# A change to a kernel

A Trainium2 kernel in raw Bass. Each change is traced through the code before it is run; then its result is given, and at the end why.

## The inputs

The reference program's inputs, by name, type and shape:

~~~text
L0_attn_x: float32 [8, 1024, 128]
L0_attn_qkv_w: float32 [128, 384]
L0_attn_qkv_b: float32 [384]
L0_attn_gate_w: float32 [128, 128]
L0_attn_gate_b: float32 [128]
L0_attn_ln_g: float32 [128]
L0_attn_ln_b: float32 [128]
L0_ffn_router_w: float32 [8, 128]
L0_ffn_router_b: float32 [8]
L0_ffn_temperature: float32 [1]
L0_ffn_wg: float32 [8, 128, 256]
L0_ffn_wp: float32 [8, 128, 256]
L0_ffn_wo: float32 [8, 256, 128]
~~~

## The kernel

This version passes the check below. Parts that the changes do not touch are left out, as marked.

~~~python
from contextlib import ExitStack
import concourse.bass as bass
from concourse import mybir
F32 = mybir.dt.float32
F32R = mybir.dt.float32r
BF16 = mybir.dt.bfloat16
I32 = mybir.dt.int32
U32 = mybir.dt.uint32
ALU = mybir.AluOpType
ACT = mybir.ActivationFunctionType
AX_X = mybir.AxisListType.X
LN_EPS = 1e-5
DEN_EPS = 1e-6
# ... lines 14 to 17 left out
def sparse_block_kernel(nc, x, qkv_w, qkv_b, gate_w, gate_b, ln_g, ln_b,
                        router_w, router_b, temperature, wg, wp, wo, out):
    P = nc.NUM_PARTITIONS
    B, T, D = x.shape
    E, _, FF = wg.shape
    C = T // P
    NT = B * C
    G = 4
    GW = G * P
    NG = NT // G
    GB = C // G
    D1 = D + 1
# ... lines 30 to 33 left out
    W = 2 * P
# ... lines 35 to 38 left out
    NE = PAIRS + SINGLES
    MIXED = NE - FULL
    NB = 19
# ... lines 42 to 47 left out
    BASE, Z = slice(0, D), slice(D, 2 * D)
    GATE_UP, TOKEN, GATE_LOW, SLOT_UP = range(2 * D, 2 * D + 4)
    ROW_UP, ROW = 2 * D + 2, 2 * D + 4
# ... lines 51 to 53 left out
    W_EXPERT = DOWN.stop
# ... lines 55 to 62 left out
    def width(n):
        return 1 + (listed(n) < PAIRS)
    def tiles_before(n):
        return sum(width(m) for m in range(n))
# ... lines 67 to 70 left out
    GONE_LAST, GONE_BUT_LAST = gone_after(NE - 1), gone_after(NE - 1 - NB)
    assert all((gone_after(n), gone_after(n - NB)) == (GONE_LAST, GONE_BUT_LAST) for n in range(NE - AHEAD, NE))
    with ExitStack() as ctx:
# ... lines 74 to 79 left out
        rows = sb("rows", [P, NT, ROW])
        with ExitStack() as late:
            def last_use(name, shape, dt=F32):
                return late.enter_context(nc.sbuf_tensor(name, shape, dt))
            with nc.sbuf_tensor("w_plain", [P, 2, 4 * FF], F32) as w_plain:
                pass
            w_now = last_use("w_now", [P, 2, 4 * FF], F32R)
            lead_row = last_use("lead_row", [P, LEAD, 2, ROW])
            with nc.sbuf_tensor("xT_plain", [P, 2, W], F32) as xT_plain:
                pass
            xT_high = last_use("xT_high", [P, 2, W], F32R)
        with nc.sbuf_tensor("z_split", [P, NT, P], F32R) as z_split:
            pass
        zT = sb("zT", [P, NT, P])
        ident = sb("ident", [P, P])
# ... lines 95 to 98 left out
        with nc.sbuf_tensor("w_high", [P, 4 * D], F32R) as w_high:
            pass
        w_raw = sb("w_raw", [P, 4 * D])
        w_in = sb("w_in", [P, 4 * D])
        with nc.sbuf_tensor("w_low", [P, 4 * D], F32R) as w_low:
            pass
        w_sum = sb("w_sum", [P, 4 * D])
        bias_row = sb("bias_row", [P, 4 * D])
# ... lines 107 to 109 left out
        rw_raw = sb("rw_raw", [E, D])
# ... lines 111 to 118 left out
        w_lv = sb("w_lv", [P, E + D])
        with nc.sbuf_tensor("w_split", [P, E, W_EXPERT], F32R) as w_split:
            pass
        with nc.sbuf_tensor("w_first", [P, E * W_EXPERT - NT * LV], F32), nc.sbuf_tensor("lv", [P, NT, LV], F32) as lv:
# ... lines 123 to 216 left out
        with ExitStack() as early:
# ... lines 218 to 228 left out
            state = first("state", [P, C, D1])
            den = first("den", [P, G])
            rden = first("rden", [P, G])
        xT_low = sb("xT_low", [P, 2, W], F32R)
        relu = sb("relu", [P, 2, FB * W])
        hT = sb("hT", [P, 3, FB, W])
        w_whole = sb("w_whole", [P, E, 2 * FF])
        psum = ctx.enter_context(nc.psum_tensor("psum", [P, 8, 512], F32))
# ... lines 237 to 241 left out
        (stat_step, var_ready, sqrt_out, scale_ready, z_act, z_dve, z_pool, zT_ready, zT_act, zT_dve, base_done) = steps(
            "stat_step var_ready sqrt_out scale_ready z_act z_dve z_pool zT_ready zT_act zT_dve base_done")
        lv_ready = [sem(f"lv_ready{g}") for g in range(NG)]
        (v_biased, w_lv_ready, lv_act, lv_dve) = steps("v_biased w_lv_ready lv_act lv_dve")
        ew_loaded = [sem(f"ew_loaded{e}") for e in range(E)]
        (route_dve, route_act, route_pe) = steps("route_dve route_act route_pe")
        (projections_rounded, projections_divided, z_rounded, z_divided) = steps(
            "projections_rounded projections_divided z_rounded z_divided")
        (g_ready, k_ready, q_ready, th_done, kg_done, ek_done, eq_done, kp_done, qp_done) = steps(
            "g_ready k_ready q_ready th_done kg_done ek_done eq_done kp_done qp_done")
        (a_ready, a_masked, kt_ready, kt_saved, s_ready, s_saved, o_ready, den_step, row_done,
         o_chunk, chunk_step) = steps(
            "a_ready a_masked kt_ready kt_saved s_ready s_saved o_ready den_step row_done "
            "o_chunk chunk_step")
        (whole_loaded, w_rounded, w_divided, class_counted, pack_ready, gate_step, gates_summed, gates_inverted) = steps(
            "whole_loaded w_rounded w_divided class_counted pack_ready gate_step gates_summed gates_inverted")
        row_in = [sem(f"row_in{q}") for q in range(NB)]
        row_out = [sem(f"row_out{q}") for q in range(NB)]
        (row_turned, xT_rounded, xT_ready, w_copied, g_up, u_up, relu_done, h_done, wo_done,
         y_saved, landed) = steps(
            "row_turned xT_rounded xT_ready w_copied g_up u_up relu_done h_done wo_done y_saved landed")
        WQ, WK, WG, WV = (slice(i * D, (i + 1) * D) for i in range(4))
        REST = slice(0, 3 * D)
# ... lines 265 to 269 left out
        assert all(n > FREED_BY[e] for n, e in SPLIT_AFTER.items()) and FREED_BY[E - 1] == NG - 1
        BLOCKS = [(0, C), (C, 2 * C)] + [(t0, t0 + 2 * C) for t0 in range(2 * C, NT, 2 * C)]
# ... lines 272 to 282 left out
        assert all(sorted(sum(lines, ())) == list(range(NG)) for lines in (
# ... lines 284 to 292 left out
        PLACED_STEP = CLASS_STEP + 2
        SLOTS_STEP = PLACED_STEP + 3
        WIDE_STEP = SLOTS_STEP + 9
        TABLES_STEP = WIDE_STEP + 46
        ROUTE_BANK = 2
        COUNT = slice(K * NT, K * NT + K2)
# ... lines 299 to 304 stand in the diff
        def z_high(n):
            return group(n % 2, z_split)
        def z_low(n):
            return group(n, z_split)
        def bank_q(n):
            return 1 if n <= EARLY else 2
        PE_COL_MAX, PE_COL_SPREAD, PE_COL_SUM = 1, 2, 3
        PE_COUNTS = PE_COL_SUM + SINKHORN_ITERS
        PE_CLASSES = PE_COUNTS + 1
        PE_SLOTS = PE_CLASSES + 1
        PE_WIDE = PE_SLOTS + 1
        def states_before(n):
# ... lines 317 to 322 stand in the diff
            at = 2 * ((n - LEAD) % NB)
            return rows[:, at:at + 2, :]
        def pack_reader(engine):
            packs = {}
            def expert(a, i):
                at = listed(a * NE + i)
                k = a * NPACK + at // PACK
                if k not in packs:
                    _, (packs[k],) = nc.values_load_multi_w_load_instructions(
                        packed_no[:, k:k + 1], engines=[engine], min_val=0, max_val=E ** PACK - 1, bass_reorder=False,
                        skip_runtime_bounds_check_because="eight class numbers below 8 in base 8")
                return (packs[k] >> (3 * (at % PACK))) & (E - 1)
            return expert
        block = ctx.enter_context(nc.Block())
        @block.sync
        def _(sp):
            for b in range(B):
                sp.dma_start(rows[:, b * C:(b + 1) * C, BASE], x_view[b]).then_inc(x_in[b], 16)
            def load_expert(e):
                sp.dma_start(w_expert[:, e, LOW][:, 0:FF], wg[e]).then_inc(ew_loaded[e], 16)
                sp.dma_start(w_expert[:, e, LOW][:, FF:2 * FF], wp[e]).then_inc(ew_loaded[e], 16)
                sp.dma_start(w_expert[:, e, DOWN].rearrange("p (b d) -> p b d", b=FB),
                             wo[e].rearrange("(b p) d -> p b d", p=P)).then_inc(ew_loaded[e], 16)
            load_expert(0)
            sp.wait_ge(const_ready, NCONST)
            sp.dma_start(by_lower.rearrange("(n p) r -> p n r", p=P),
                         blank[:].unsqueeze(1).to_broadcast([P, 2 * (NBLOCK + 1), ROW])).then_inc(lower_cleared, 16)
            sp.dma_start(by_upper.rearrange("(n p) r -> p n r", p=P),
                         blank[:, 0:ROW_UP].unsqueeze(1).to_broadcast([P, 2 * (NBLOCK + 1), ROW_UP])).then_inc(upper_cleared, 16)
            def load_row(n, source, columns):
                q, tiles = n % NB, width(n)
                if n >= NB:
                    sp.wait_ge(row_out[q], gone_after(n - NB))
                first = sp.value_load(row_tile[:, n // NE, listed(n):listed(n) + 1], min_val=0, max_val=2 * NBLOCK)
                if n == 0:
                    sp.wait_ge(q_ready, NG - 1)
                if n < LEAD:
                    sp.wait_ge(scattered, sp.value_load(lead_need[:, n:n + 1], min_val=16 * SOON, max_val=16 * NT))
                if n == LEAD:
                    sp.wait_ge(scattered, 16 * NT)
                if NE <= n < NE + FULL:
                    most = sp.value_load(need_no[:, n - NE:n - NE + 1], min_val=1, max_val=NE - AHEAD)
                    last = sp.value_load(need_last[:, n - NE:n - NE + 1], min_val=GONE_BUT_LAST, max_val=GONE_LAST)
                    sp.wait_ge(landed, most)
                    for m in range(NE - AHEAD, NE):
                        sp.wait_ge(row_out[m % NB], last)
                if n == NE + FULL:
                    sp.wait_ge(landed, NE - AHEAD)
                    for m in range(NE - AHEAD, NE):
                        sp.wait_ge(row_out[m % NB], GONE_LAST)
                sp.dma_start(row(n)[:, 0:tiles, 0:columns],
                             source.rearrange("(t p) r -> p t r", p=P)[:, bass.ds(first, tiles), :]).then_inc(row_in[q], 16)
            for e in range(1, E - 1):
                sp.wait_ge(o_ready, FREED_BY[e] + 1)
                load_expert(e)
            sp.wait_ge(route_dve, TABLES_STEP)
            for n in range(LEAD):
# ... lines 380 to 386 stand in the diff
                if n == FRONT + 2:
                    load_expert(E - 1)
                load_row(n, by_lower, ROW)
            for n in range(NE, 2 * NE):
                load_row(n, by_upper, ROW_UP)
            for n in range(2 * NE - NB, 2 * NE):
                sp.wait_ge(row_out[n % NB], gone_after(n))
        @block.gpsimd
        def _(pool):
            pool.memset(ones[:], 1.0).then_inc(const_ready, 1)
            pool.memset(ident[:], 0.0).then_inc(const_ready, 1)
# ... lines 398 to 401 left out
            pool.memset(tile_h[:], float(W)).then_inc(const_ready, 1)
# ... lines 403 to 409 left out
            count_up(rows[:, :, TOKEN].bitcast(U32), [[P, NT]], 0, 1)
# ... lines 411 to 413 left out
            pool.affine_select(out=ident[:], in_=ident[:], compare_op=ALU.not_equal, fill=1.0, base=0,
# ... lines 415 to 433 left out
            def normalise(g):
                pool.wait_ge(scale_ready, block_of[g] + 1)
                for t in range(g * G, (g + 1) * G):
                    last = pool.tensor_scalar(rows[:, t, Z], rows[:, t, BASE], rs[:, 1, t:t + 1], z_off[:, t:t + 1],
                                              ALU.mult, ALU.add)
                last.then_inc(z_pool, 1)
# ... lines 440 to 478 left out
            for n in range(NG):
                for t in range(n * G, (n + 1) * G):
                    last = pool.tensor_scalar(rows[:, t, BASE], rows[:, t, BASE], r1p[:, t:t + 1],
                                              base_off[:, t:t + 1], ALU.mult, ALU.add)
                last.then_inc(base_done, 1)
# ... lines 484 to 488 left out
            pool.wait_ge(route_dve, RANKED_STEP)
# ... lines 490 to 504 left out
            pool.tensor_tensor(rows[:, :, GATE_LOW], first_low, gate_scale, ALU.mult)
            gate(pool.tensor_tensor(rows[:, :, GATE_UP], second_low, gate_scale, ALU.mult))
            pool.wait_ge(lower_cleared, 16)
            pool.wait_ge(route_dve, SLOTS_STEP)
            for n in range(NG):
                for t in range(n * G, (n + 1) * G):
                    if t == SOON:
                        pool.wait_ge(scattered, 16 * SOON)
                    pool.wait_ge(row_done, t + 1)
                    pool.indirect_dma_start(by_lower, bass.IndirectOffsetOnAxis(ap=slot_u[:, t:t + 1], axis=0),
                                            rows[:, t, :], None)\
                        .then_inc(scattered, 16)
            last_upper = pool.to_reg(NBLOCK * W - 1)
            last_token = pool.to_reg(NTOK - 1)
            pool.wait_ge(upper_cleared, 16)
            for n in range(NE):
                q = n % NB
                for k in range(width(n)):
                    pool.wait_ge(y_saved, tiles_before(n) + k + 1)
                    pool.indirect_dma_start(by_upper, bass.IndirectOffsetOnAxis(
                        ap=row(n)[:, k, SLOT_UP:SLOT_UP + 1].bitcast(U32), axis=0),
                        row(n)[:, k, 0:ROW_UP], None, bounds_check=last_upper, oob_is_err=False)\
                        .then_inc(row_out[q], 16)
                if n >= AHEAD:
                    pool.wait_ge(row_out[(n - AHEAD) % NB], gone_after(n - AHEAD))
                    pool.sem_inc(landed, 1)
            for n in range(NE, 2 * NE):
                q = n % NB
                for k in range(width(n)):
                    pool.wait_ge(y_saved, tiles_before(n) + k + 1)
                    pool.indirect_dma_start(out_rows, bass.IndirectOffsetOnAxis(
                        ap=row(n)[:, k, TOKEN:TOKEN + 1].bitcast(U32), axis=0),
                        row(n)[:, k, BASE], None, bounds_check=last_token, oob_is_err=False)\
                        .then_inc(row_out[q], 16)
        @block.scalar
        def _(act):
# ... lines 541 to 545 left out
            act.dma_start(w_raw[:, WV], qkv_w[:, 2 * D:3 * D]).then_inc(v_loaded, 16)
            act.dma_start(bias_row[:, WV], qkv_b[2 * D:3 * D].partition_broadcast(P)).then_inc(v_loaded, 16)
# ... lines 548 to 556 left out
            act.activation(rden[:, 0:1], ones[:, 0:1], ACT.Sqrt)
            def normalise(g):
                act.wait_ge(scale_ready, block_of[g] + 1)
                for t in range(g * G, (g + 1) * G):
                    last = act.activation(rows[:, t, Z], rows[:, t, BASE], ACT.Identity,
                                          bias=z_off[:, t:t + 1], scale=rs[:, 1, t:t + 1])
                last.then_inc(z_act, 1)
            def save_lv(g):
                act.wait_ge(lv_ready[g], 1)
                act.activation(lv[:, g * G:(g + 1) * G, 0:E + D].rearrange("p (b k) x -> p b k x", b=2),
                               psum[:, lv_bank[g]:lv_bank[g] + 2, 0:2 * (E + D)].rearrange("p b (k x) -> p b k x", k=2),
                               ACT.Copy).then_inc(lv_act, 1)
            root(0)
            act.dma_start(w_raw[:, 0:2 * D], qkv_w[:, 0:2 * D]).then_inc(w_loaded, 16)
            act.dma_start(w_raw[:, WG], gate_w).then_inc(w_loaded, 16)
            normalise(0)
            act.dma_start(bias_row[:, 0:2 * D], qkv_b[0:2 * D].partition_broadcast(P)).then_inc(w_loaded, 16)
# ... lines 574 to 586 left out
            act.activation(w_sum[:, REST], psum[:, 7, REST], ACT.Copy).then_inc(w_sum_saved, 1)
# ... lines 588 to 616 left out
            def exp_query(n):
                act.wait_ge(q_ready, n + 1)
                if n > 0:
                    act.wait_ge(qp_done, n)
# ... lines 621 to 628 left out
            def save_kt(n):
# ... lines 630 to 632 left out
                act.activation(ktok[:], psum[:, 3, :].rearrange("p (g t) -> p g t", g=G), ACT.Copy)\
                   .then_inc(kt_saved, 1)
            def save_state(n, c):
# ... lines 636 to 639 left out
                if b > 0:
                    act.wait_ge(o_ready, GB * (b - 1) + (1 if cb + 1 < G else 2))
                act.activation(state[:, cb + 1, :], psum[:, 5, 0:D1], ACT.Copy).then_inc(s_saved, 1)
            def round_expert(e):
                act.wait_ge(ew_loaded[e], 48)
                act.activation(w_split[:, e, HIGH], w_expert[:, e, LOW], ACT.Copy).then_inc(w_rounded, 1)
            def round_z(n):
                act.wait_ge(q_ready, n - 1)
                act.activation(z_high(n), group(n), ACT.Copy).then_inc(z_rounded, 1)
            tanh_gate(0)
            act.wait_ge(route_dve, SHIFTED)
# ... lines 651 to 654 left out
            act.wait_ge(route_dve, COL_SHIFTED)
# ... lines 656 to 658 left out
            act.activation(w_high[:, REST], w_in[:, REST], ACT.Copy).then_inc(projections_rounded, 1)
# ... lines 660 to 675 left out
            save_state(1, 2)
            save_kt(2)
            save_state(2, 0)
            save_state(2, 1)
            save_state(2, 2)
            exp_key(3)
# ... lines 682 to 700 stand in the diff
                save_state(n, 3)
                if n in SPLIT_AFTER:
# ... lines 703 to 710 stand in the diff
                if width(n) == 1:
                    act.activation(w_plain[:, n % 2, 0:2 * FF], w_whole[:, bass.ds(number, 1), :].rearrange("p a f -> p (a f)"),
                                   ACT.Copy).then_inc(w_copied, 1)
                else:
                    act.activation(w_now[:, n % 2, :], w_split[:, bass.ds(number, 1), 0:4 * FF].rearrange("p a f -> p (a f)"),
                                   ACT.Copy).then_inc(w_copied, 1)
            def round_xT(n):
                if width(n) == 1:
                    return
# ... lines 720 to 726 stand in the diff
                if width(n) == 1:
                    act.wait_ge(u_up, n + 1)
                    act.activation(relu[:, n % 2, 0:FF], psum[:, 2 * (n % 2), 0:FF], ACT.Relu).then_inc(relu_done, 1)
                else:
                    act.wait_ge(g_up, n + 1)
# ... lines 732 to 740 stand in the diff
                round_xT(n0 + 1)
                for i in range(-2, NE - 1):
                    n = n0 + i
                    if a == 0 and i == FRONT + 12:
                        round_expert(E - 1)
                    if i + 2 < NE:
                        save_relu(n + 2)
                    if i + 4 < NE:
                        if n + 4 == FIRST_PASS.index(PAIRS):
                            act.wait_ge(whole_loaded, 32)
                        copy_weights(n + 4, expert(a, i + 4))
                        round_xT(n + 4)
                    elif a == 0 and i + 4 < NE + 2:
                        act.wait_ge(w_divided, E)
                        copy_weights(n + 4, expert(1, i + 4 - NE))
        @block.vector
        def _(dve):
# ... lines 758 to 767 left out
            def router_weights():
# ... lines 769 to 771 left out
                rw_link(dve.reciprocal(rtemp[:], temp_c[:]))
# ... lines 773 to 779 left out
            def value_weights():
                dve.wait_ge(v_biased, 1)
                dve.wait_ge(w_summed, 1)
                dve.tensor_tensor(w_lv[:, E:E + D], bias_row[:, WV], psum[:, 1, 0:D], ALU.add).then_inc(w_lv_ready, 1)
            stat_count, stat_put, stat_link = chain_on(stat_step)
            def batch_stats(b):
                dve.wait_ge(x_in[b], 16)
                for t in range(b * C, (b + 1) * C):
                    last = dve.bn_stats(stats[:, t, :], rows[:, t, BASE])
                stat_put(last)
            def block_variances(k):
                ts = slice(*BLOCKS[k])
                dve.wait_ge(stat_step, stat_count[0])
                stat_put(dve.tensor_tensor(m_sum[:, ts, :], stats[:, ts, 1:3], stats[:, ts, 4:6], ALU.add))
                stat_link(dve.tensor_tensor(m_dif[:, ts], stats[:, ts, 1], stats[:, ts, 4], ALU.subtract))
                stat_link(dve.scalar_tensor_tensor(m_dif2[:, ts], m_dif[:, ts], 0.25, m_dif[:, ts], ALU.mult, ALU.mult))
                stat_link(dve.scalar_tensor_tensor(var[:, ts], m_sum[:, ts, 1], 1.0 / D, m_dif2[:, ts],
                                                   ALU.mult, ALU.add))
                dve.tensor_scalar(va[:, 0, ts], var[:, ts], LN_EPS, None, ALU.add)
                dve.tensor_scalar(va[:, 1, ts], var[:, ts], 1.0 + LN_EPS, LN_EPS * LN_EPS, ALU.mult, ALU.add)\
                   .then_inc(var_ready, 1)
            def block_scales(k):
                ts = slice(*BLOCKS[k])
                dve.wait_ge(sqrt_out, k + 1)
                stat_link(dve.reciprocal(rs[:, :, ts], sq[:, :, ts]))
                dve.scalar_tensor_tensor(z_off[:, ts], m_sum[:, ts, 0], -0.5, rs[:, 1, ts], ALU.mult, ALU.mult)\
# ... lines 806 to 810 left out
            def save_lv(g):
                dve.wait_ge(lv_ready[g], 1)
                dve.tensor_copy(lv[:, g * G:(g + 1) * G, 0:E + D].rearrange("p (b k) x -> p b k x", b=2),
                                psum[:, lv_bank[g]:lv_bank[g] + 2, 0:2 * (E + D)]
                                .rearrange("p b (k x) -> p b k x", k=2)).then_inc(lv_dve, 1)
            def normalise(g):
                dve.wait_ge(scale_ready, block_of[g] + 1)
                for t in range(g * G, (g + 1) * G):
                    last = dve.tensor_scalar(rows[:, t, Z], rows[:, t, BASE], rs[:, 1, t:t + 1], z_off[:, t:t + 1],
                                             ALU.mult, ALU.add)
                last.then_inc(z_dve, 1)
            chain, step, link = chain_on(route_dve)
            def over_e(a):
                return a.unsqueeze(2).to_broadcast([P, NT, E])
            def by_batch(a):
                return a.rearrange("p (b c) e -> p b c e", c=C)
            def over_c(a):
                return a.rearrange("p (b e) -> p b e", e=E).unsqueeze(2).to_broadcast([P, B, C, E])
# ... lines 829 to 836 left out
            def query(n):
                dve.wait_ge(eq_done, n + 1)
                if n >= 2:
                    dve.wait_ge(o_ready, n - 1)
                dve.scalar_tensor_tensor(qp[:, n % 2].rearrange("p g t -> p (g t)"), eq[:], 1.0, psum[:, bank_q(n), :],
                                         ALU.min, ALU.max).then_inc(qp_done, 1)
# ... lines 843 to 852 left out
            def mask(n):
                dve.wait_ge(a_ready, n + 1)
                dve.tensor_tensor(scores[:, n % 2], psum[:, 4, :].rearrange("p (g t) -> p g t", g=G),
                                  causal[:].unsqueeze(1).to_broadcast([P, G, P]), ALU.mult).then_inc(a_masked, 1)
            def finish(n):
                dve.wait_ge(o_ready, n + 1)
                o = psum[:, 6:8, 0:2 * D1].rearrange("p b (k x) -> p b k x", x=D1)
                dve.tensor_scalar(den[:].rearrange("p (b k) -> p b k", b=2).unsqueeze(3), o[:, :, :, D:D1],
                                  DEN_EPS, None, ALU.add).then_inc(den_step, 1)
                dve.wait_ge(den_step, 2 * n + 1)
                dve.reciprocal(rden[:], den[:]).then_inc(den_step, 1)
                dve.wait_ge(den_step, 2 * n + 2)
                dve.wait_ge(base_done, n + 1)
                for t in range(G):
# ... lines 867 to 874 stand in the diff
                dve.reciprocal(rden[:, c:c + 1], den[:, c:c + 1]).then_inc(chunk_step, 1)
                dve.wait_ge(chunk_step, 2 * c + 2)
                dve.wait_ge(base_done, NG)
                acc = rows[:, (NG - 1) * G + c, BASE]
                dve.scalar_tensor_tensor(acc, o[:, 0:D], rden[:, c:c + 1], acc, ALU.mult, ALU.add)\
                   .then_inc(row_done, 1)
            def shift_rows(b0, b1):
                ts = slice(b0 * C, b1 * C)
                part = rA[:, ts, :]
                over_part = [P, (b1 - b0) * C, E]
                link(dve.tensor_tensor(score[:, ts, :], lv[:, ts, 0:E],
                                       root2[:, ts].unsqueeze(2).to_broadcast(over_part), ALU.mult))
                link(dve.tensor_tensor(part, score[:, ts, :], rbt[:].unsqueeze(1).to_broadcast(over_part), ALU.add))
                link(dve.tensor_reduce(t64[:, ts], part, AX_X, ALU.max))
                link(dve.tensor_tensor(part, part, t64[:, ts].unsqueeze(2).to_broadcast(over_part), ALU.subtract))
                assert b1 < B or chain[0] == SHIFTED
                bs = slice(b0 * E, b1 * E)
                link(dve.tensor_reduce(by_b_e(v64[:, bs]), by_batch(part).rearrange("p b c e -> p b e c"), AX_X, ALU.max))
                assert b1 < B or chain[0] == TOKEN_MAX
            def spread_maxima():
# ... lines 895 to 898 left out
                link(dve.reciprocal(u64[:], t64[:]))
                link(dve.tensor_scalar(diag[:], ident[0:NT, 0:NT], cmax[:], None, ALU.mult))
# ... lines 901 to 910 left out
            def column_factors(s):
                dve.wait_ge(route_pe, PE_COL_SUM + s)
                link(dve.reciprocal(v64[:], psum[:, ROUTE_BANK, 0:NT]))
            def row_factors():
                link(dve.tensor_tensor(by_batch(rC[:]), by_batch(rB[:]), over_c(v64[:]), ALU.mult))
                link(dve.tensor_reduce(t64[:], rC[:], AX_X, ALU.add))
                link(dve.reciprocal(u64[:], t64[:]))
            ranks = rank[:].unsqueeze(1).to_broadcast([P, NT, E])
            ranks_h = rank_h[:].unsqueeze(1).to_broadcast([P, NT, E])
# ... lines 920 to 932 left out
            def members():
# ... lines 934 to 939 left out
                link(dve.tensor_tensor(member[:], cls[:].unsqueeze(2).to_broadcast([P, 2, K, NT]),
                                       class_no[:].unsqueeze(1).unsqueeze(3).to_broadcast([P, 2, K, NT]),
# ... lines 942 to 947 left out
            def class_bounds():
                dve.wait_ge(route_pe, PE_CLASSES)
                link(dve.tensor_scalar(class_sum[:], psum[0:K2, ROUTE_BANK, COUNT][:, 0:1], float(W - 1), None, ALU.add))
                link(dve.tensor_scalar(class_tiles[:], class_sum[:], W.bit_length() - 1, None, ALU.arith_shift_right))
# ... lines 952 to 956 left out
            def invert_gates():
                dve.wait_ge(gates_summed, 1)
                dve.reciprocal(gate_scale, gate_scale).then_inc(gates_inverted, 1)
            def slots():
# ... lines 961 to 968 left out
                link(dve.tensor_copy(rows[:, :, SLOT_UP].bitcast(U32), slot[:, 1, :]))
# ... lines 970 to 1029 left out
            finish(0)
# ... lines 1031 to 1040 left out
            finish(1)
# ... lines 1042 to 1045 left out
            def pair_bounds():
                link(dve.tensor_scalar(pair_sum[:], class_sum[:], -float(P), None, ALU.add))
                link(dve.tensor_scalar(pair_no[:], pair_sum[:], W.bit_length() - 1, None, ALU.arith_shift_right))
# ... lines 1049 to 1052 left out
                link(dve.tensor_scalar(soon_no[:], soon_sum[:], W.bit_length() - 1, None, ALU.arith_shift_right))
# ... lines 1054 to 1057 left out
            def save_bounds():
                dve.wait_ge(o_ready, EARLY + 1)
# ... lines 1060 to 1062 left out
            entry_full, entry_mixed = slice(0, FULL), slice(FULL, NE)
            def over_entries(values, count):
                return values.unsqueeze(2).to_broadcast([1, 2, count, values.shape[2]])
            def over_classes(values, classes):
                return values.unsqueeze(1).unsqueeze(3).to_broadcast([1, 2, values.shape[1], classes])
# ... lines 1068 to 1089 left out
            def lead_parts():
                link(dve.tensor_tensor(lead_part[:], in_later[:, 0, 0:LEAD], soon_more[:].unsqueeze(1)
                                       .to_broadcast([1, LEAD, K - 1]), ALU.mult))
                link(dve.tensor_reduce(lead_sum[:], lead_part[:], AX_X, ALU.add))
            def pair_tiles():
                link(dve.tensor_reduce(pair_sum_s, pair_part, AX_X, ALU.add))
                link(dve.scalar_tensor_tensor(tile_f, pair_sum_s, 2.0, tile_at[:].unsqueeze(1).to_broadcast([1, 2, NE]),
                                              ALU.mult, ALU.add))
            def need_parts():
                link(dve.tensor_tensor(pair_part[:, 0, entry_full], in_later[:, 1, entry_full],
                                       pair_len[:].unsqueeze(1).to_broadcast([1, FULL, K - 1]), ALU.mult))
            def single_classes():
# ... lines 1102 to 1110 left out
            def single_tiles():
# ... lines 1112 to 1115 left out
            def single_changes():
# ... lines 1117 to 1122 left out
            def single_places():
# ... lines 1124 to 1128 left out
            def row_tiles():
                step(dve.tensor_copy(row_tile[:], tile_f))
                step(dve.tensor_scalar(need_first[:], need[:], pair_end[:, 0:1], float(FRONT), ALU.add, ALU.max))
                link(dve.tensor_tensor(shifted, entry_cls.rearrange("o a (r k) -> o (a r) k", k=PACK),
                                       powers[:].unsqueeze(1).to_broadcast([1, 2 * NPACK, PACK]), ALU.mult))
            def entry_numbers():
                step(dve.tensor_scalar(need_no[:], need_first[:], float(MIXED), float(NE - AHEAD), ALU.add, ALU.min))
                step(dve.tensor_scalar(last_part[:], need_first[:], float(NE - AHEAD - MIXED),
                                       float(GONE_LAST - GONE_BUT_LAST), ALU.is_gt, ALU.mult))
                link(dve.tensor_reduce(packed[:], shifted, AX_X, ALU.add))
                step(dve.tensor_scalar(need_last[:], last_part[:], float(GONE_BUT_LAST), None, ALU.add))
                link(dve.tensor_copy(packed_no[:], packed[:]))
                assert chain[0] == TABLES_STEP, chain[0] - TABLES_STEP
            def divide_expert(e):
# ... lines 1143 to 1154 stand in the diff
                if n == EARLY:
                    pair_bounds()
                    divide_projections()
                if n + 1 < NG:
                    gate_key(n + 1)
                    if SPLIT <= n + 2 < NG:
                        divide_z(n + 2)
# ... lines 1162 to 1170 left out
            for c in range(G):
                finish_last(c)
            def rest_xT(n):
                if width(n) == 1:
                    dve.wait_ge(row_turned, n + 1)
                    if n >= 2:
                        dve.wait_ge(u_up, n - 1)
# ... lines 1178 to 1184 stand in the diff
                dve.wait_ge(u_up, n + 1)
                if n >= 3:
                    dve.wait_ge(wo_done, n - 2)
                if width(n) == 1:
                    dve.tensor_tensor(hT[:, n % 3, :, 0:P], relu[:, n % 2, 0:FF].rearrange("p (f t) -> p f t", f=FB),
                                      psum[:, 2 * (n % 2), FF:2 * FF].rearrange("p (f t) -> p f t", f=FB), ALU.mult)\
# ... lines 1191 to 1194 left out
            def save_y(n):
                dve.wait_ge(wo_done, n + 1)
                by = (GATE_LOW, GATE_UP)[n // NE]
                for k in range(width(n)):
                    target = row(n)[:, k, BASE]
                    dve.scalar_tensor_tensor(target, psum[:, 4 + n % 2, k * D:(k + 1) * D],
                                             row(n)[:, k, by:by + 1], target, ALU.mult, ALU.add)\
                       .then_inc(y_saved, 1)
            for a in range(2):
                n0 = a * NE
                rest_xT(n0)
                rest_xT(n0 + 1)
                for i in range(-2, NE - 1):
                    n = n0 + i
# ... lines 1209 to 1217 left out
        def _(pe):
            pe.wait_ge(rw_loaded, 16 * 3)
            pe.wait_ge(const_ready, NCONST)
            pe.transpose(psum[:, 3, 0:E], rw_raw[:], ident[0:E, 0:E]).then_inc(rw_pe, 1)
# ... lines 1222 to 1231 left out
            def turn_z(g):
                if g in ACT_Z:
                    pe.wait_ge(z_act, ACT_Z.index(g) + 1)
                elif g in DVE_Z:
# ... lines 1236 to 1240 left out
                for t in range(G):
                    last = pe.transpose(psum[:, turn_bank[g], t * P:(t + 1) * P], rows[:, g * G + t, Z], ident[:])
                last.then_inc(zT_ready, 1)
            def logits_values(g):
# ... lines 1245 to 1247 left out
                for t in range(G):
                    last = pe.matmul(psum[:, lv_bank[g] + t // 2, (t % 2) * (E + D):(t % 2 + 1) * (E + D)],
                                     zT[:, g * G + t, :], w_lv[:], start=True, stop=True)
                last.then_inc(lv_ready[g], 1)
# ... lines 1252 to 1256 left out
            pe.matmul(psum[:, 1, 0:D], b_wide[:], w_raw[:, WV], start=True, stop=False)
            pe.matmul(psum[:, 1, 0:D], minus[:], w_in[:, WV], start=False, stop=True).then_inc(w_summed, 1)
# ... lines 1259 to 1295 left out
            def project(n, what):
# ... lines 1297 to 1310 left out
                if what == "k":
                    if n > EARLY + 1:
                        pe.wait_ge(kg_done, n)
                    elif n > 0:
                        pe.wait_ge(qp_done, n)
                    product(psum[:, 1, :], WK).then_inc(k_ready, 1)
                if what == "q":
                    if n <= EARLY:
                        pe.wait_ge(kg_done, n + 1)
                    elif n == EARLY + 1:
                        pe.wait_ge(route_dve, PLACED_STEP)
                    else:
                        pe.wait_ge(qp_done, n)
                    product(psum[:, bank_q(n), :], WQ).then_inc(q_ready, 1)
            def out_chunk(n, c):
                b, cb = n // GB, G * (n % GB) + c
                if c == 0:
                    pe.wait_ge(a_masked, n + 1)
                    if n > 0:
                        pe.wait_ge(row_done, n * G)
                if n == NG - 1:
                    o = psum[:, LAST_BANKS[c], 0:D1]
                else:
                    o = psum[:, 6 + c // 2, (c % 2) * D1:(c % 2 + 1) * D1]
                last = pe.matmul(o, scores[:, n % 2, c, :], lv[:, n * G + c, V1], start=True, stop=(cb == 0))
                if cb > 0:
                    pe.wait_ge(s_saved, (C - 1) * b + cb)
# ... lines 1338 to 1343 stand in the diff
                b, cb = n // GB, G * (n % GB) + c
                if c == 0:
                    pe.wait_ge(kt_saved, n + 1)
                if cb < C - 1:
                    if b > 0 or cb > 0:
                        pe.wait_ge(s_saved, (C - 1) * b + cb)
                    pe.matmul(psum[:, 5, 0:D1], ktok[:, c, :], lv[:, n * G + c, V1],
                              start=(cb == 0), stop=True, skip_group_check=True).then_inc(s_ready, 1)
            def route_maxima():
                pe.wait_ge(route_dve, TOKEN_MAX)
                pe.transpose(psum[0:NT, ROUTE_BANK, 0:P], v64[:], ident[:]).then_inc(route_pe, 1)
            def route_spread():
                pe.wait_ge(route_dve, DIAG)
                pe.matmul(psum[:, ROUTE_BANK, 0:NT], ones[0:NT, :], diag[:], start=True, stop=True)\
                  .then_inc(route_pe, 1)
            def route_sums(s):
                pe.wait_ge(route_dve, col_summed(s))
                target = psum[:, ROUTE_BANK, 0:NT].rearrange("p (b e) -> p b e", e=E)
                weighted = rC[:].rearrange("p (b c) e -> p b c e", c=C)
                for c in range(C):
                    last = pe.matmul(target, ones[:], weighted[:, :, c, :], start=(c == 0), stop=(c == C - 1))
                last.then_inc(route_pe, 1)
            def route_counts():
                pe.wait_ge(route_dve, MEMBER_STEP)
                for a in range(2):
                    for k in range(K):
                        at = COUNT.start + a * K + k
                        last = pe.matmul(psum[0:NT, ROUTE_BANK, at:at + 1], member[:, a, k, :], ones_h[:, 0:1],
                                         start=True, stop=True)
                last.then_inc(route_pe, 1)
            def route_totals():
                pe.wait_ge(route_dve, TILE_SUM_STEP)
# ... lines 1376 to 1379 left out
            def route_places():
                pe.wait_ge(route_dve, CLASS_STEP)
                pe.wait_ge(a_masked, EARLY)
                for a, bank in PLACES:
# ... lines 1384 to 1389 left out
                    last = pe.matmul(place.rearrange("p (k t) -> p k t", t=NT), tile_h[:],
                                     class_before[:, a * K:(a + 1) * K].unsqueeze(2).to_broadcast([K2, K, NT]),
                                     start=False, stop=True)
                last.then_inc(route_pe, 1)
            def route_wide():
                pe.wait_ge(route_dve, WIDE_STEP)
                pe.matmul(psum[:, 7, WIDE], ones_h[0:K2, :], wide[:].rearrange("q w a k -> q (w a k)"),
                          start=True, stop=True).then_inc(route_pe, 1)
            def score(n):
                pe.wait_ge(kp_done, n + 1)
                pe.wait_ge(qp_done, n + 1)
                if n == EARLY:
                    pe.wait_ge(route_dve, PLACED_STEP)
                if n > 0:
                    pe.wait_ge(a_masked, n)
                for c in range(G):
                    last = pe.matmul(psum[:, 4, c * P:(c + 1) * P], kp[:, n % 2, c, :], qp[:, n % 2, c, :],
                                     start=True, stop=True)
                last.then_inc(a_ready, 1)
            def turn_key(n):
                if n > 0:
                    pe.wait_ge(kt_saved, n)
# ... lines 1412 to 1417 stand in the diff
            route_maxima()
            project(0, "q")
            route_spread()
            project(1, "g")
            project(1, "k")
            route_sums(0)
# ... lines 1424 to 1460 left out
            for n in range(EARLY, NG):
                ahead = n + 1 < NG
                if ahead:
                    project(n + 1, "g")
                score(n)
                turn_key(n)
                if not ahead:
# ... lines 1468 to 1473 stand in the diff
                project(n + 1, "q")
                add_state(n, 1)
                out_chunk(n, 0)
                out_chunk(n, 1)
                add_state(n, 2)
                if n == EARLY:
                    route_wide()
# ... lines 1481 to 1502 stand in the diff
                            at = half * FF + f * P
                            last = pe.matmul(psum[:, 2 * (n % 2), at:at + P], w_plain[:, n % 2, at:at + P],
                                             xT_plain[:, n % 2, 0:P], start=True, stop=True)
                        last.then_inc(signal, 1)
                    return
                x_high, x_low = xT_high[:, n % 2, :], xT_low[:, n % 2, :]
                for half, signal in enumerate((g_up, u_up)):
                    for f in range(FB):
                        at = half * FF + f * P
                        high, low = w_now[:, n % 2, at:at + P], w_now[:, n % 2, 2 * FF + at:2 * FF + at + P]
                        target = psum[:, 2 * (n % 2) + half, f * W:(f + 1) * W]
                        pe.matmul(target, high, x_high, start=True, stop=False)
                        pe.matmul(target, high, x_low, start=False, stop=False)
                        last = pe.matmul(target, low, x_high, start=False, stop=True)
                    last.then_inc(signal, 1)
            def down(n, number):
# ... lines 1519 to 1521 left out
                if n == 0:
                    pe.wait_ge(row_done, NT)
                w_down = w_expert[:, :, DOWN]
                for k in range(width(n)):
                    for f in range(FB):
                        weights = w_down[:, bass.ds(number, 1), f * D:(f + 1) * D].rearrange("p a d -> p (a d)")
                        last = pe.matmul(psum[:, 4 + n % 2, k * D:(k + 1) * D], hT[:, n % 3, f, k * P:(k + 1) * P],
                                         weights, start=(f == 0), stop=(f == FB - 1))
                last.then_inc(wo_done, 1)
            for e in range(E - 1):
                pe.wait_ge(ew_loaded[e], 48)
            pe.wait_ge(route_dve, TABLES_STEP)
            expert = pack_reader(mybir.EngineType.PE)
            for a in range(2):
# ... lines 1536 to 1543 stand in the diff
                        up(n + 2)
                    if 0 <= i + 1 < NE:
                        down(n + 1, expert(a, i + 1))
                    if i + 4 < NE:
                        turn_row(n + 4)
_INS = ["L0_attn_x", "L0_attn_qkv_w", "L0_attn_qkv_b", "L0_attn_gate_w", "L0_attn_gate_b", "L0_attn_ln_g",
        "L0_attn_ln_b", "L0_ffn_router_w", "L0_ffn_router_b", "L0_ffn_temperature", "L0_ffn_wg", "L0_ffn_wp",
# ... lines 1551 to 1566 left out
~~~

## The check

Each version is built for the chip and then run in the instruction-level simulator with its race detector on. The run must end, and the outputs must be finite and agree with the reference within bounds. A version can fail by a data race, a semaphore race, a deadlock, NaN or inf, wrong values, a read of memory that it has not written, or a refusal by the build. The simulator fills memory that was never written with NaN and refuses most reads of bytes that still belong to an earlier tile.

## Change 1, to the kernel above

~~~diff
--- before.py
+++ after.py
@@ -299,6 +299,7 @@
         SOON_COUNT = slice(K * NT + K2, K * NT + K2 + 1)
         WIDE = slice(464, 464 + 6 * (K + 1))
         LAST_BANKS = (6, 7, 3, 4)
+        FIRST_BANK = 2
         PLACES = [(0, ROUTE_BANK), (1, 4)]
         def group(n, of=zT):
             return of[:, n * G:(n + 1) * G, :].rearrange("p g t -> p (g t)")
@@ -317,6 +318,10 @@
             return (C - 1) * (n // GB) + G * (n % GB)
         def turn_of(n):
             return n // NB + 1
+        def turned_to(n):
+            if n < 2:
+                return psum[:, FIRST_BANK, n * W:(n + 1) * W]
+            return psum[:, 6 + n % 2, 0:W]
         def row(n):
             if n < LEAD:
                 return lead_row[:, n]
@@ -380,7 +385,7 @@
                 load_row(n, by_lower, ROW)
             for n in range(LEAD, NE):
                 if n == LEAD + 4:
-                    sp.wait_ge(o_chunk, G)
+                    sp.wait_ge(o_chunk, G + 1)
                     sp.dma_start(w_whole[:, :, 0:FF], wg.rearrange("e p f -> p e f")).then_inc(whole_loaded, 16)
                 if n == LEAD + 6:
                     sp.dma_start(w_whole[:, :, FF:2 * FF], wp.rearrange("e p f -> p e f")).then_inc(whole_loaded, 16)
@@ -682,19 +687,34 @@
             relu_key(3)
             exp_query(3)
             save_state(2, 3)
+            def copy_first(half):
+                part = slice(half * 2 * FF, (half + 1) * 2 * FF)
+                last = act.activation(w_now[:, 0, part],
+                                      w_split[:, bass.ds(first_expert, 1), part].rearrange("p a f -> p (a f)"), ACT.Copy)
+                if half == 1:
+                    last.then_inc(w_copied, 1)
             for n in range(EARLY, NG):
                 ahead = n + 1 < NG
                 if ahead:
                     tanh_gate(n + 1)
                 save_kt(n)
+                if not ahead:
+                    act.wait_ge(route_dve, TABLES_STEP)
+                    expert = pack_reader(mybir.EngineType.Activation)
+                    first_expert = expert(0, 0)
+                    act.wait_ge(w_divided, E - 1)
                 if SPLIT <= n + 2 < NG:
                     round_z(n + 2)
                 save_state(n, 0)
                 if ahead:
                     exp_query(n + 1)
+                else:
+                    copy_first(0)
                 save_state(n, 1)
                 if ahead:
                     exp_key(n + 1)
+                else:
+                    copy_first(1)
                 save_state(n, 2)
                 if ahead:
                     relu_key(n + 1)
@@ -703,8 +723,6 @@
                     round_expert(SPLIT_AFTER[n])
                 if n == NG - 2:
                     round_expert(E - 2)
-            act.wait_ge(route_dve, TABLES_STEP)
-            expert = pack_reader(mybir.EngineType.Activation)
             def copy_weights(n, number):
                 if n >= 2:
                     act.wait_ge(u_up, n - 1)
@@ -720,7 +738,7 @@
                 act.wait_ge(row_turned, n + 1)
                 if n >= 2:
                     act.wait_ge(u_up, n - 1)
-                act.activation(xT_high[:, n % 2], psum[:, 6 + n % 2, 0:W], ACT.Copy).then_inc(xT_rounded, 1)
+                act.activation(xT_high[:, n % 2], turned_to(n), ACT.Copy).then_inc(xT_rounded, 1)
             def save_relu(n):
                 if n >= 2:
                     act.wait_ge(h_done, n - 1)
@@ -732,9 +750,6 @@
                     act.activation(relu[:, n % 2], psum[:, 2 * (n % 2), :], ACT.Relu).then_inc(relu_done, 1)
             for a in range(2):
                 n0 = a * NE
-                if a == 0:
-                    act.wait_ge(w_divided, E - 1)
-                    copy_weights(0, expert(0, 0))
                 round_xT(n0)
                 if a == 0:
                     copy_weights(1, expert(0, 1))
@@ -867,8 +882,25 @@
                     acc = rows[:, n * G + t, BASE]
                     dve.scalar_tensor_tensor(acc, o[:, t // 2, t % 2, 0:D], rden[:, t:t + 1], acc,
                                              ALU.mult, ALU.add).then_inc(row_done, 1)
+            def finish_half(h):
+                n = NG - 2
+                if h == 0:
+                    dve.wait_ge(o_chunk, 1)
+                else:
+                    dve.wait_ge(o_ready, n + 1)
+                ts = slice(2 * h, 2 * h + 2)
+                o = psum[:, 6 + h, 0:2 * D1].rearrange("p (k x) -> p k x", x=D1)
+                dve.tensor_scalar(den[:, ts].unsqueeze(2), o[:, :, D:D1], DEN_EPS, None, ALU.add).then_inc(den_step, 1)
+                dve.wait_ge(den_step, 2 * (n + h) + 1)
+                dve.reciprocal(rden[:, ts], den[:, ts]).then_inc(den_step, 1)
+                dve.wait_ge(den_step, 2 * (n + h) + 2)
+                dve.wait_ge(base_done, n + 1)
+                for t in range(2 * h, 2 * h + 2):
+                    acc = rows[:, n * G + t, BASE]
+                    dve.scalar_tensor_tensor(acc, o[:, t % 2, 0:D], rden[:, t:t + 1], acc,
+                                             ALU.mult, ALU.add).then_inc(row_done, 1)
             def finish_last(c):
-                dve.wait_ge(o_chunk, c + 1)
+                dve.wait_ge(o_chunk, c + 2)
                 o = psum[:, LAST_BANKS[c], 0:D1]
                 dve.tensor_scalar(den[:, c:c + 1], o[:, D:D1], DEN_EPS, None, ALU.add).then_inc(chunk_step, 1)
                 dve.wait_ge(chunk_step, 2 * c + 1)
@@ -1143,12 +1175,18 @@
                 dve.wait_ge(w_rounded, e + 1)
                 dve.tensor_tensor(w_split[:, e, LOW], w_expert[:, e, LOW], w_split[:, e, HIGH].bitcast(F32), ALU.subtract)\
                    .then_inc(w_divided, 1)
+            def tables_end():
+                row_tiles()
+                entry_numbers()
             BEFORE_QUERY = {6: soon_ends, 8: lead_parts, 10: need_parts, 12: lead_waits, 13: need_sums}
             BEFORE_KEY = {4: class_lengths, 5: later_classes, 6: pair_parts, 7: pair_classes, 8: pair_tiles,
-                          9: single_classes, 10: single_tiles, 11: single_changes, 12: single_places, 13: row_tiles,
-                          14: entry_numbers}
+                          9: single_classes, 10: single_tiles, 11: single_changes, 12: single_places, 13: tables_end,
+                          14: lambda: finish_half(0)}
             for n in range(EARLY, NG):
-                finish(n - 1)
+                if n < NG - 1:
+                    finish(n - 1)
+                else:
+                    finish_half(1)
                 if n == EARLY + 1:
                     save_bounds()
                 mask(n)
@@ -1178,7 +1216,7 @@
                     dve.tensor_copy(xT_plain[:, n % 2, 0:P], psum[:, 6 + n % 2, 0:P]).then_inc(xT_ready, 1)
                     return
                 dve.wait_ge(xT_rounded, pairs_before(n) + 1)
-                dve.tensor_tensor(xT_low[:, n % 2], psum[:, 6 + n % 2, 0:W], xT_high[:, n % 2].bitcast(F32),
+                dve.tensor_tensor(xT_low[:, n % 2], turned_to(n), xT_high[:, n % 2].bitcast(F32),
                                   ALU.subtract).then_inc(xT_ready, 1)
             def product(n):
                 dve.wait_ge(relu_done, n + 1)
@@ -1338,6 +1376,8 @@
                     last = pe.matmul(o, qp[:, n % 2, c, :], state[:, cb, :], start=False, stop=True)
                 if n == NG - 1:
                     last.then_inc(o_chunk, 1)
+                elif n == NG - 2 and c == 1:
+                    last.then_inc(o_chunk, 1)
                 elif c == G - 1:
                     last.then_inc(o_ready, 1)
             def add_state(n, c):
@@ -1412,6 +1452,15 @@
                 for c in range(G):
                     last = pe.transpose(psum[:, 3, c * P:(c + 1) * P], kp[:, n % 2, c, :], ident[:])
                 last.then_inc(kt_ready, 1)
+            def turn_row(n):
+                pe.wait_ge(row_in[n % NB], 16 * turn_of(n))
+                if n >= 2:
+                    pe.wait_ge(xT_ready, n - 1)
+                else:
+                    pe.wait_ge(qp_done, NG)
+                for k in range(width(n)):
+                    last = pe.transpose(turned_to(n)[:, k * P:(k + 1) * P], row(n)[:, k, Z], ident[:])
+                last.then_inc(row_turned, 1)
             pe.wait_ge(w_step, 6)
             project(0, "g")
             project(0, "k")
@@ -1468,6 +1517,8 @@
                     for c in range(G):
                         add_state(n, c)
                         out_chunk(n, c)
+                    turn_row(0)
+                    turn_row(1)
                     continue
                 project(n + 1, "k")
                 add_state(n, 0)
@@ -1481,22 +1532,13 @@
                 out_chunk(n, 2)
                 add_state(n, 3)
                 out_chunk(n, 3)
-            def turn_row(n):
-                pe.wait_ge(row_in[n % NB], 16 * turn_of(n))
-                if n >= 2:
-                    pe.wait_ge(xT_ready, n - 1)
-                else:
-                    pe.wait_ge(row_done, NT - G + n + 1)
-                for k in range(width(n)):
-                    last = pe.transpose(psum[:, 6 + n % 2, k * P:(k + 1) * P], row(n)[:, k, Z], ident[:])
-                last.then_inc(row_turned, 1)
             def up(n):
                 pe.wait_ge(w_copied, n + 1)
                 pe.wait_ge(xT_ready, n + 1)
                 if n >= 2:
                     pe.wait_ge(h_done, n - 1)
-                if n == 1:
-                    pe.wait_ge(row_done, NT - 1)
+                if n < 2:
+                    pe.wait_ge(row_done, NT - 2 + n)
                 if width(n) == 1:
                     for half, signal in enumerate((g_up, u_up)):
                         for f in range(FB):
@@ -1536,8 +1578,9 @@
                 n0 = a * NE
                 if a == 1:
                     pe.wait_ge(ew_loaded[E - 1], 48)
-                turn_row(n0)
-                turn_row(n0 + 1)
+                if a == 1:
+                    turn_row(n0)
+                    turn_row(n0 + 1)
                 for i in range(-2, NE - 1):
                     n = n0 + i
                     if i + 2 < NE:
~~~

### Trace

1. The diff in order:
 - `FIRST_BANK = 2` is new, and `turned_to(n)` puts turned rows 0 and 1 in PSUM bank 2, columns 0:256 and 256:512 (W = 2·128). Later rows stay in banks 6 and 7.
 - SP's wait for the `w_whole` load goes from `o_chunk` G to G + 1.
 - ACT: `copy_first` fills `w_now[:, 0]` in two halves during the last attention group. The waits on `TABLES_STEP` and `w_divided` move there, and `copy_weights(0)` goes.
 - `round_xT` and `rest_xT` read `turned_to(n)`.
 - DVE: `finish_half` splits `finish(NG - 2)`, and `finish_last` waits on `c + 2`.
 - `tables_end` joins two table functions at 13. Entry 14 becomes `finish_half(0)`.
 - PE: one new `o_chunk` increment at (NG-2, 1). `turn_row` is moved and called right after the last chunks. Its wait becomes `qp_done >= NG`. `up` waits on `row_done`.

2. `o_chunk` counts. PE adds 1 at group NG-2, c = 1, then four in group NG-1. `finish_last(0)` waits for 2, `finish_last(3)` for 5, SP for 5. Each value belongs to one chunk, since PE completes matmuls in program order. The group NG-2 increment at c = 3 still falls to `o_ready`. This closes.

3. `den_step` counts, with NG = 16 as the table keys 13 and 14 suggest. `finish(13)` ends at 28. `finish_half(0)` has n + h = 14 and waits for 29, then 30. `finish_half(1)` has 15 and waits for 31, then 32. `row_done` still gains two and two, so `out_chunk(15, 0)` meets its 60. `finish_half(0)` reads bank 6 after chunk 1, while PE goes on into bank 7 for chunks 2 and 3. The two engines are in different banks here.

4. Can `finish_half(0)` hang DVE? It needs `out_chunk(14, 1)`, which needs `mask(14)` (earlier on DVE), `row_done` 56 from `finish(13)`, and ACT's `save_state(14, 0)`. `project(15, "q")` stands before it on PE and waits for `qp_done` 15, from `query(14)`. Nothing printed on this path needs the key work of group 15. No cycle shows.

5. Can the moved ACT waits hang? `TABLES_STEP` is reached in DVE's iteration 13, with the same order of steps as before. `w_divided >= E - 1` needs `round_expert(E - 2)`, issued by ACT at n = NG-2, ahead of the wait. The call of `divide_expert(E - 2)` is in left-out lines; the printed lines show no dependence back on ACT's last group.

6. Does `copy_first` overwrite live bytes? `late` closes before `z_split` and `zT` are placed, so `w_now` shares their start. `relu` holds `FB * W` columns per slot and is filled from one 512-column bank, so FB is 2 and FF is 256. Then `w_now[:, 0]` is 4·256·4 = 4096 bytes, which is z groups 0 and 1, the two `z_high` slots. Their last reader is `project(15, "q")`. ACT has waited in `exp_query(15)` for `q_ready` 16 before `copy_first(0)`, so those reads are complete. The operands are SBUF to SBUF on ACT, and the source bytes are covered by `w_divided`. Closed.

7. Who owns bank 2 before `turn_row(0)`? Queries after EARLY use it: PE writes, ACT's `exp_query` reads, DVE's `query` reads and then raises `qp_done`. `qp_done >= 16` follows all of these, `query` itself waiting on `eq_done`. Closed. Afterwards `up(1)` writes banks 2 and 3. It waits for `xT_ready` 2, after both readings of bank 2, and `row_done` NT - 1, which covers chunk 2 in bank 3.

8. Banks 6 and 7 at `turn_row(2)` and `turn_row(3)`. These hold last chunks 0 and 1 until `row_done` NT-3 and NT-2. `up(0)` waits for NT-2 and precedes `turn_row(2)` on PE. `down(0)` waits for NT before using bank 4. Closed.

9. Is bank 2 safe while both rows are turned? PE runs
 `turn_row(0)`
 `turn_row(1)`
 back to back. `turn_row(0)` ends with `last.then_inc(row_turned, 1)`. ACT's `round_xT(0)` waits `act.wait_ge(row_turned, n + 1)`, value 1, and reads `psum[:, 2, 0:256]`. `turn_row(1)` waits only for `row_in[1]` and `qp_done`, both independent of `round_xT(0)`, and writes `psum[:, 2, 256:512]`. So a PE write and an ACT read hit the same bank on all quadrants, with disjoint columns and no order between them.

10. Does something else hold ACT until row 1 is turned? Before `round_xT(0)` ACT has `save_state` and `copy_first`; none waits for `row_turned` 2. The width-1 early return does not apply, since `copy_first` fills the four-part pair weights for row 0. Before the change the rows went to banks 6 and 7, so the same signals were harmless. The Trainium skill's PSUM page says that two engines on one bank and quadrant collide even at disjoint columns, and that guarding must be by bank. The kernel itself follows that: `save_relu` at width 1, where both halves share a bank, waits for `u_up` rather than `g_up`.

11. A second pair follows. DVE's `rest_xT(0)` reads bank 2 after `xT_rounded` 1, while ACT goes on through `copy_weights(1)` to `round_xT(1)`, which reads bank 2 after `row_turned` 2. Nothing makes ACT wait for `xT_ready` 1. The same page counts ACT and DVE reads of one bank as a collision.

12. `turn_row(0)` waits for a row whose load needs `scattered`, which needs `row_done`. All last-group chunks are issued on PE before it, so DVE and GpSimd can proceed. No deadlock.

13. Weighing: counts, aliasing and waits for progress all close. What stays open is bank 2, where `turn_row(1)` writes beside `round_xT(0)`, the first conflict met; the read pair of step 11 comes later. Whether the accesses overlap in time depends on the arrival of `row_in[1]`, but no semaphore separates them. The forecast is a PSUM bank conflict reported as a data race.

Verdict before the run: it fails with a data race (chance of passing: 34 in 100).

### Result

The version failed with a data race.

~~~text
PsumBankConflict: PSUM bank conflict (core 0): Activation READ(psum) and the earlier PE WRITE(psum) both use PSUM bank 2, partitions 0-31, and nothing orders them: the earlier instruction is PE instruction #651 and engine Activation is only synchronized with PE instructions through #649.
Prior Instruction I-7128 :  PE Matmult out=[dt.float32@psum_set+1408:[[4096, 128], [1, 128]]] in=[dt.float32@ident_set:[[128, 128], [1, 128]], dt.float32@lead_row_set+908:[[3120, 128], [1, 128]]] start_tensor_calc=True stop_tensor_calc=True is_transpose=True tile_size=(128, 128) tile_position=(0, 0)  update:S[row_turned]++1
Current Instruction I-3292 : ACT Activation wait:S[row_turned]>=1 out=[dt.float32r@xT_high_set:[[512, 128], [1, 256]]] in=[dt.float32@psum_set+1024:[[4096, 128], [1, 256]], 0, 1, 0] func=ActivationFunctionType.Copy  update:S[xT_rounded]++1
~~~

## Trying a fix

Step 9 found this fault. PE #651 writes `psum_set+1408`, bank 2 column 384, from `lead_row_set+908`: row 1, k = 1. Activation reads from +1024 after `row_turned` 1, synchronized only through #649. Separate banks also cure step 11; bank 5 is released by the final `s_saved` wait.

~~~diff
--- before.py
+++ after.py
@@ -300,5 +300,5 @@
         WIDE = slice(464, 464 + 6 * (K + 1))
         LAST_BANKS = (6, 7, 3, 4)
-        FIRST_BANK = 2
+        FIRST_BANKS = (2, 5)
         PLACES = [(0, ROUTE_BANK), (1, 4)]
         def group(n, of=zT):
@@ -321,5 +321,5 @@
         def turned_to(n):
             if n < 2:
-                return psum[:, FIRST_BANK, n * W:(n + 1) * W]
+                return psum[:, FIRST_BANKS[n], 0:W]
             return psum[:, 6 + n % 2, 0:W]
         def row(n):
~~~

Row 0 keeps bank 2 and row 1 gets bank 5, so neither the write beside `round_xT(0)` nor the two reads share a bank. `out_chunk(15, 3)` waits for every `s_saved`, which frees bank 5. `up(1)` waits for `xT_ready` 2 before `down(1)` writes bank 5. No count changes. The remaining risks are a left-out user of bank 5 and a later fault that this conflict hid; both look small. Chance of passing: 86 in 100.

The patched version passed the check.

The run confirms that two banks remove the reported pair; the patched version was not run on a chip. The patch cures the fault. It adds no wait and gives up nothing of the change: both rows are still turned straight after the last chunks. Keeping both rows in bank 2 would instead need added order, for example: either `turn_row(1)` waits for `xT_ready` 1, or `round_xT(0)` waits for `row_turned` 2 and `round_xT(1)` for `xT_ready` 1.

## Why change 1 failed

The rule that decides the case is the one on the Trainium skill's PSUM page: two engines on one bank × quadrant collide even at disjoint columns, with wrong data and error 1004. The collision happens on a chip when the accesses overlap in time.

Before the change the rows went to `psum[:, 6 + n % 2, 0:W]`, two banks, so a `row_turned` increment for each row sufficed.

The trace in hindsight. The forecast was right, by the right cause. Step 9 decided it.

Step 3 took NG = 16 from the table keys; the counts hold under it. Step 5 rested on the left-out call of `divide_expert(E - 2)`.

The patched version's pass settles, for the check, the deadlock doubts of steps 4, 5 and 12. The second pair, step 11's two reads, goes with the same edit: row 1 is then in bank 5.

To carry over. When a change moves two PSUM results that are produced in succession into one bank, check that every reader of the first result on another engine is ordered against the second write, before it or after it, and that reads of the bank by different engines are ordered against each other. Disjoint columns do not separate engines within a bank and quadrant.
